# DLRM tower: merging the chunked W1 and Z loads into fewer DMAs, with matching semaphore counts, and tidying the schedule assertions and the gather helper

A Trainium2 kernel in raw Bass, reviewed for correctness before it was run.

## The reference

~~~python
import numpy as np
import jax
import jax.numpy as jnp
def _softmax(x, axis=-1):
    return jax.nn.softmax(x, axis=axis)
def _gelu(x):
    return jax.nn.gelu(x, approximate=True)
def _silu(x):
    return jax.nn.silu(x)
def _sigmoid(x):
    return jax.nn.sigmoid(x)
def _layernorm(x, axis=-1, eps=1e-05):
    m = jnp.mean(x, axis=axis, keepdims=True)
    v = jnp.var(x, axis=axis, keepdims=True)
    return (x - m) / jnp.sqrt(v + eps)
def _scatter_add(tgt, idx, src, axis=0):
    return tgt.at[idx].add(src)
def _segment_sum(src, seg, n):
    return jax.ops.segment_sum(src, seg, n)
kernel_name = 'mk_dlrm_tower_d1_rec_r8_3e0854'
def setup_inputs(seed: int=0):
    np.random.seed(seed)
    _w = jnp.asarray
    def _rec_inputs():
        import jax
        import jax.numpy as jnp
        _tk = jax.random.key(seed)
        dense_ctx = jax.random.normal(jax.random.fold_in(_tk, 190), (2048, 16), jnp.float32)
        ids = jnp.stack([jax.random.randint(jax.random.fold_in(_tk, 200 + f), (2048,), 0, v, jnp.int32) for f, v in enumerate([1250, 12500, 125000, 1250, 1000, 1250, 12500, 12500, 12500, 1250, 1250, 1250, 1000, 12500, 12500, 1250, 1000, 1250, 12500, 1000, 12500, 1250, 1000, 1250, 1250, 1000, 1250])], axis=1)
        tbl_0 = 0.05 * jax.random.normal(jax.random.fold_in(_tk, 500 + 0), (1250, 128), jnp.float32)
        tbl_1 = 0.05 * jax.random.normal(jax.random.fold_in(_tk, 500 + 1), (12500, 128), jnp.float32)
        tbl_2 = 0.05 * jax.random.normal(jax.random.fold_in(_tk, 500 + 2), (125000, 128), jnp.float32)
        tbl_3 = 0.05 * jax.random.normal(jax.random.fold_in(_tk, 500 + 3), (1250, 128), jnp.float32)
        tbl_4 = 0.05 * jax.random.normal(jax.random.fold_in(_tk, 500 + 4), (1000, 128), jnp.float32)
        tbl_5 = 0.05 * jax.random.normal(jax.random.fold_in(_tk, 500 + 5), (1250, 128), jnp.float32)
        tbl_6 = 0.05 * jax.random.normal(jax.random.fold_in(_tk, 500 + 6), (12500, 128), jnp.float32)
        tbl_7 = 0.05 * jax.random.normal(jax.random.fold_in(_tk, 500 + 7), (12500, 128), jnp.float32)
        tbl_8 = 0.05 * jax.random.normal(jax.random.fold_in(_tk, 500 + 8), (12500, 128), jnp.float32)
        tbl_9 = 0.05 * jax.random.normal(jax.random.fold_in(_tk, 500 + 9), (1250, 128), jnp.float32)
        tbl_10 = 0.05 * jax.random.normal(jax.random.fold_in(_tk, 500 + 10), (1250, 128), jnp.float32)
        tbl_11 = 0.05 * jax.random.normal(jax.random.fold_in(_tk, 500 + 11), (1250, 128), jnp.float32)
        tbl_12 = 0.05 * jax.random.normal(jax.random.fold_in(_tk, 500 + 12), (1000, 128), jnp.float32)
        tbl_13 = 0.05 * jax.random.normal(jax.random.fold_in(_tk, 500 + 13), (12500, 128), jnp.float32)
        tbl_14 = 0.05 * jax.random.normal(jax.random.fold_in(_tk, 500 + 14), (12500, 128), jnp.float32)
        tbl_15 = 0.05 * jax.random.normal(jax.random.fold_in(_tk, 500 + 15), (1250, 128), jnp.float32)
        tbl_16 = 0.05 * jax.random.normal(jax.random.fold_in(_tk, 500 + 16), (1000, 128), jnp.float32)
        tbl_17 = 0.05 * jax.random.normal(jax.random.fold_in(_tk, 500 + 17), (1250, 128), jnp.float32)
        tbl_18 = 0.05 * jax.random.normal(jax.random.fold_in(_tk, 500 + 18), (12500, 128), jnp.float32)
        tbl_19 = 0.05 * jax.random.normal(jax.random.fold_in(_tk, 500 + 19), (1000, 128), jnp.float32)
        tbl_20 = 0.05 * jax.random.normal(jax.random.fold_in(_tk, 500 + 20), (12500, 128), jnp.float32)
        tbl_21 = 0.05 * jax.random.normal(jax.random.fold_in(_tk, 500 + 21), (1250, 128), jnp.float32)
        tbl_22 = 0.05 * jax.random.normal(jax.random.fold_in(_tk, 500 + 22), (1000, 128), jnp.float32)
        tbl_23 = 0.05 * jax.random.normal(jax.random.fold_in(_tk, 500 + 23), (1250, 128), jnp.float32)
        tbl_24 = 0.05 * jax.random.normal(jax.random.fold_in(_tk, 500 + 24), (1250, 128), jnp.float32)
        tbl_25 = 0.05 * jax.random.normal(jax.random.fold_in(_tk, 500 + 25), (1000, 128), jnp.float32)
        tbl_26 = 0.05 * jax.random.normal(jax.random.fold_in(_tk, 500 + 26), (1250, 128), jnp.float32)
        _rk = jax.random.fold_in(_tk, 7)
        W_top1 = 0.0521996 * jax.random.normal(jax.random.fold_in(_tk, 801), (367, 512), jnp.float32)
        W_top2 = 0.0441942 * jax.random.normal(jax.random.fold_in(_tk, 802), (512, 256), jnp.float32)
        W_top3 = 0.0625 * jax.random.normal(jax.random.fold_in(_tk, 803), (256, 1), jnp.float32)
        b_top1 = jnp.zeros((512,), jnp.float32)
        b_top2 = jnp.zeros((256,), jnp.float32)
        return (dense_ctx, ids, tbl_0, tbl_1, tbl_2, tbl_3, tbl_4, tbl_5, tbl_6, tbl_7, tbl_8, tbl_9, tbl_10, tbl_11, tbl_12, tbl_13, tbl_14, tbl_15, tbl_16, tbl_17, tbl_18, tbl_19, tbl_20, tbl_21, tbl_22, tbl_23, tbl_24, tbl_25, tbl_26, W_top1, b_top1, W_top2, b_top2, W_top3)
    dense_ctx, ids, tbl_0, tbl_1, tbl_2, tbl_3, tbl_4, tbl_5, tbl_6, tbl_7, tbl_8, tbl_9, tbl_10, tbl_11, tbl_12, tbl_13, tbl_14, tbl_15, tbl_16, tbl_17, tbl_18, tbl_19, tbl_20, tbl_21, tbl_22, tbl_23, tbl_24, tbl_25, tbl_26, W_top1, b_top1, W_top2, b_top2, W_top3 = _rec_inputs()
    def _L0_rec_setup():
        import jax, jax.numpy as jnp
        import numpy as np
        NUM_FEATURES = 27
        EMBED_DIM = 128
        BATCH = 4096
        key = jax.random.key(seed)
        inputs = jax.random.normal(key, (BATCH, NUM_FEATURES, EMBED_DIM), dtype=jnp.float32)
        return {'inputs': inputs}
    _L0_rec_all = _L0_rec_setup()
    _L0_rec_in = {k: v for k, v in _L0_rec_all.items() if k in ()}
    del _L0_rec_all
    return {'dense_ctx': dense_ctx, 'ids': ids, 'tbl_0': tbl_0, 'tbl_1': tbl_1, 'tbl_2': tbl_2, 'tbl_3': tbl_3, 'tbl_4': tbl_4, 'tbl_5': tbl_5, 'tbl_6': tbl_6, 'tbl_7': tbl_7, 'tbl_8': tbl_8, 'tbl_9': tbl_9, 'tbl_10': tbl_10, 'tbl_11': tbl_11, 'tbl_12': tbl_12, 'tbl_13': tbl_13, 'tbl_14': tbl_14, 'tbl_15': tbl_15, 'tbl_16': tbl_16, 'tbl_17': tbl_17, 'tbl_18': tbl_18, 'tbl_19': tbl_19, 'tbl_20': tbl_20, 'tbl_21': tbl_21, 'tbl_22': tbl_22, 'tbl_23': tbl_23, 'tbl_24': tbl_24, 'tbl_25': tbl_25, 'tbl_26': tbl_26, 'W_top1': W_top1, 'b_top1': b_top1, 'W_top2': W_top2, 'b_top2': b_top2, 'W_top3': W_top3}
def reference(dense_ctx, ids, tbl_0, tbl_1, tbl_2, tbl_3, tbl_4, tbl_5, tbl_6, tbl_7, tbl_8, tbl_9, tbl_10, tbl_11, tbl_12, tbl_13, tbl_14, tbl_15, tbl_16, tbl_17, tbl_18, tbl_19, tbl_20, tbl_21, tbl_22, tbl_23, tbl_24, tbl_25, tbl_26, W_top1, b_top1, W_top2, b_top2, W_top3):
    import jax
    import jax.numpy as jnp
    def _L0_rec_ref(inputs):
        import jax, jax.numpy as jnp
        import numpy as np
        NUM_FEATURES = 27
        EMBED_DIM = 128
        BATCH = 4096
        interactions = jnp.einsum('bnd,bmd->bnm', inputs, inputs)
        n = inputs.shape[1]
        i, j = jnp.triu_indices(n, k=1)
        return interactions[:, i, j]
    e = jnp.stack([tbl_0[ids[:, 0]], tbl_1[ids[:, 1]], tbl_2[ids[:, 2]], tbl_3[ids[:, 3]], tbl_4[ids[:, 4]], tbl_5[ids[:, 5]], tbl_6[ids[:, 6]], tbl_7[ids[:, 7]], tbl_8[ids[:, 8]], tbl_9[ids[:, 9]], tbl_10[ids[:, 10]], tbl_11[ids[:, 11]], tbl_12[ids[:, 12]], tbl_13[ids[:, 13]], tbl_14[ids[:, 14]], tbl_15[ids[:, 15]], tbl_16[ids[:, 16]], tbl_17[ids[:, 17]], tbl_18[ids[:, 18]], tbl_19[ids[:, 19]], tbl_20[ids[:, 20]], tbl_21[ids[:, 21]], tbl_22[ids[:, 22]], tbl_23[ids[:, 23]], tbl_24[ids[:, 24]], tbl_25[ids[:, 25]], tbl_26[ids[:, 26]]], axis=1)
    z = _L0_rec_ref(e)
    z = z.reshape(z.shape[0], -1)
    h = jnp.concatenate([z, dense_ctx], axis=1)
    h = jnp.maximum(h @ W_top1 + b_top1, 0.0)
    h = jnp.maximum(h @ W_top2 + b_top2, 0.0)
    y = h @ W_top3
    return y
_drawn_inputs = setup_inputs
def setup_inputs(seed=0):
    import zlib
    import numpy as np
    out = dict(_drawn_inputs(seed))
    spreads = {'b_top1': (0.0, 0.1), 'b_top2': (0.0, 0.1)}
    factors = {}
    for name, (base, spread) in spreads.items():
        noise = np.random.default_rng([zlib.crc32(name.encode()), seed]).standard_normal(out[name].shape)
        drawn = base * np.exp(spread * noise) if base else spread * noise
        out[name] = jnp.asarray(drawn.astype(out[name].dtype))
    for name, factor in factors.items():
        out[name] = (out[name] * factor).astype(out[name].dtype)
    return out
~~~

## The kernel before

This version passed the check below.

~~~python
from contextlib import ExitStack
import concourse.bass as bass
from concourse import mybir
ALU = mybir.AluOpType
ACT = mybir.ActivationFunctionType
F32 = mybir.dt.float32
F32R = mybir.dt.float32r
F16 = mybir.dt.float16
I32 = mybir.dt.int32
P = 128
DMA = 16
SPLIT_ROWS = 125
ONEHOT = (4, 12, 16, 19, 22, 25, 24, 26)
GATHERED = ((0, 1, 4), (5, 1, 4), (9, 1, 3), (13, 1, 3), (17, 3, 3), (18, 3, 2))
def weight_order(F, rows):
    pair = {}
    for i in range(F):
        for j in range(i + 1, F):
            pair[i, j] = len(pair)
    order = [pair[min(i, (i + s) % F), max(i, (i + s) % F)]
             for s in range(F // 2, 0, -1) for i in range(F - 1, -1, -1)]
    return order + list(range(len(pair), rows))
def dlrm_tower(nc, dense_ctx, ids, tables, W1, b1, W2, b2, W3, out):
    batch, F = ids.shape
    D = tables[0].shape[1]
    ND = dense_ctx.shape[1]
    H1, H2 = W1.shape[1], W2.shape[1]
    TILES = batch // P
    UT = 2
    UNITS = TILES // UT
    UB = UT * P
    GROUP = 4
    QP = P // GROUP
    PAIRS = F * (F - 1) // 2
    K1 = -(-(PAIRS + ND) // P)
    C1, C2 = H1 // P, H2 // P
    assert D == P and F <= QP and PAIRS + ND == W1.shape[0] and TILES % UT == 0
    TG = [[f0 + step * n for n in range(count)] for f0, step, count in GATHERED]
    NT = len(TG)
    TH = NT // 2
    assert NT % 2 == 0 and sorted(sum(TG, []) + list(ONEHOT)) == list(range(F))
    slot_of = {f: n for n, f in enumerate(sum(TG, []))}
    EXTRA = ONEHOT[-2:]
    for f in EXTRA:
        slot_of[f] = len(slot_of)
    NF = len(slot_of)
    NO = len(ONEHOT)
    VR = SPLIT_ROWS
    chunks = [tables[f].shape[0] // VR for f in ONEHOT]
    first_chunk = [sum(chunks[:n]) for n in range(NO)]
    CMAX = max(chunks)
    kinds = sorted(set(chunks))
    RP = NO // 2
    CH = CMAX // 2
    assert all(tables[f].shape[0] % (2 * VR) == 0 and tables[f].shape[0] < 2048 for f in ONEHOT)
    assert NO % 4 == 0 and all(chunks[2 * r] == chunks[2 * r + 1] for r in range(RP))
    SG = 4
    NS = P // GROUP // SG
    S = F // 2
    assert F % 2 and S * F == PAIRS
    BLOCKS = ((0, S + 1, 1, F, 0), (S + 1, F, S + 2, F, 0), (S + 1, F, 0, S, 1))
    DRAM_ROWS = F * (S + 2 * F)
    Z_START = F * F - S * F - (F - 1)
    z_parts = [(c, min(P, PAIRS - c * P)) for c in range(K1)]
    dense_row = PAIRS - (K1 - 1) * P
    assert 0 < dense_row and dense_row + ND <= P
    ZD = DMA * (K1 + 1)
    MS = C1 + C2 + 1
    RELUS = C1 + C2
    def steps(line):
        return [(step[0], int(step[1])) for step in line.split()]
    PHASE_A = steps("T0 O0 G0 G1 G2 T1 G3 Z0 G4 O1 G5 T2 G6 G7 O2 C0 T3 O3 C1 O4 T4 O5 C2 T5 O6 Z1 O7 C3")
    PHASE_B = steps("T0 M0 M1 G0 G1 T1 M2 G2 M3 T2 G3 H0 G4 T3 M4 G5 M5 G6 T4 G7 M6 T5 H1")
    LAST_A = steps("T0 O0 G0 G1 G2 T1 G3 Z0 G4 O1 G5 T2 G6 G7 O2 C0 T3 O3 C1 O4 T4 O5 C2 T5 X0 Z1")
    LAST_B = steps("T0 T1 G0 T2 G1 T3 G2 G3 T4 G4 T5 G5 X1 G6 G7")
    FIRST_A = steps("O0 O1 C0 T0 T1 O2 T2 O3 C1 T3 O4 T4 O5 C2 T5 O6 O7 C3")
    FIRST_B = steps("T0 G0 G1 T1 G2 H0 G3 T2 G4 H1 G5 T3 G6 T4 G7 T5")
    HS = (("H", 0), ("H", 1))
    every = sorted([("O", h) for h in range(2 * RP)] + [("T", q) for q in range(NT)] * 2 +
                   [("G", s) for s in range(NS)] + list(HS) +
                   [("C", r) for r in range(RP)])
    TAIL = [(UNITS - 2, m) for m in range(MS - 1)] + [(UNITS - 1, 0), (UNITS - 1, 1), (UNITS - 2, MS - 1)] + \
           [(UNITS - 1, m) for m in range(2, MS)]
    SPLIT_BEFORE = [(UNITS - 2, C1), (UNITS - 2, C1 + 1)]
    assert sorted(FIRST_A + FIRST_B) == every
    no_extra = [step for step in every if step not in (("O", 2 * RP - 2), ("O", 2 * RP - 1), ("C", RP - 1)) + HS]
    assert sorted(LAST_A + LAST_B) == sorted(no_extra + [("G", s) for s in range(NS)] + [("X", 0), ("X", 1), ("Z", 0), ("Z", 1)])
    assert sorted(PHASE_A + PHASE_B) == sorted(every + [("G", s) for s in range(NS)] +
                                               [("M", m) for m in range(MS)] + [("Z", 0), ("Z", 1)])
    with ExitStack() as ctx:
        def sb(name, shape, dt=F32):
            return ctx.enter_context(nc.sbuf_tensor(name, shape, dt))
        def bank(name):
            return ctx.enter_context(nc.psum_tensor(name, [P, 4, P], F32))
        def sem(name):
            return ctx.enter_context(nc.semaphore(name))
        ids_sb = sb("ids_sb", [P, TILES, F], I32)
        idx = sb("idx", [P, UT, F], I32)
        idsT = sb("idsT", [NO, TILES, P], F16)
        wide = sb("wide", [P, TILES * P])
        denseT = wide[0:ND, :].rearrange("d (t p) -> d t p", t=TILES)
        y_sb = wide[QP:QP + 1, :].rearrange("o (p t) -> o p t", t=TILES)
        W1_sb = [sb(f"W1_sb{n}", [P, K1, H1], F32R) for n in range(2)]
        W2_sb = [sb(f"W2_sb{n}", [P, C1, H2], F32R) for n in range(2)]
        W3_sb = [sb(f"W3_sb{n}", [P, C2], F32R) for n in range(2)]
        W3_raw = sb("W3_raw", [P, C2])
        b1_sb = sb("b1_sb", [P, C1])
        b2_sb = sb("b2_sb", [P, C2])
        ident = sb("ident", [P, P])
        number = [sb(f"number{c}", [VR, c], I32) for c in kinds]
        numberf = [sb(f"numberf{c}", [VR, c]) for c in kinds]
        high = sb("high", [VR, sum(chunks), D], F32R)
        low = sb("low", [VR, sum(chunks), D], F32R)
        index = sb("index", [VR, NO, UB], F16)
        onehot = [sb(f"onehot{n}", [VR, 2, CH, UB], F32R) for n in range(2)]
        E = sb("E", [P, NF, D])
        ET = sb("ET", [P, UT, P, QP])
        Gs_all = sb("Gs_all", [P, F, P])
        Gs = [Gs_all[P // UT * u:P // UT * u + F, :, :] for u in range(UT)]
        RAW = F // CH
        raw = [Gs_all[0:VR, n * CH:(n + 1) * CH, :] for n in range(RAW)]
        spread_rows = [nc.dram_tensor(f"spread_rows{u}", [DRAM_ROWS, P], F32, kind="Internal").ap() for u in range(UT)]
        ids_rows = nc.dram_tensor("ids_rows", [UNITS, NO * UB], F16, kind="Internal").ap()
        whole = sb("whole", [P, K1 * H1])
        rows = whole[:, 0:TILES * (QP + ND)].rearrange("p (t c) -> p t c", t=TILES)
        W1_raw = whole[:, :].rearrange("p (c n) -> p c n", c=K1)
        W2_raw = whole[:, 0:C1 * H2].rearrange("p (c n) -> p c n", c=C1)
        Z = whole[:, 0:K1 * UB].rearrange("p (c b) -> p c b", c=K1)
        hidden = whole[:, K1 * UB:(K1 + 2) * UB].rearrange("p (n b) -> p n b", n=2)
        Zs = [sb(f"Zs{n}", [P, K1, UB], F32R) for n in range(2)]
        h1 = [sb(f"h1_{n}", [P, C1, UB], F32R) for n in range(2)]
        h2 = [sb(f"h2_{n}", [P, C2, UB], F32R) for n in range(2)]
        psT = [bank(f"psT{n}") for n in range(2)]
        psG = [bank(f"psG{n}") for n in range(2)]
        psO = [bank(f"psO{n}") for n in range(2)]
        psM = [bank(f"psM{n}") for n in range(2)]
        def flat(b):
            return b[:, :, :].rearrange("p a b -> p (a b)")
        def half(b, n):
            return flat(b)[:, n * UB:(n + 1) * UB]
        ids_landed = sem("ids_landed")
        dense_landed = sem("dense_landed")
        bias_landed = sem("bias_landed")
        cleared = sem("cleared")
        ident_ready = sem("ident_ready")
        numbers_made = sem("numbers_made")
        rows_ready = sem("rows_ready")
        raw_landed = [sem(f"raw_landed{n}") for n in range(RAW)]
        high_ready = sem("high_ready")
        low_ready = sem("low_ready")
        W_landed = [sem(f"W{n}_landed") for n in (1, 2, 3)]
        W_high = sem("W_high")
        W_low = sem("W_low")
        idx_ready = sem("idx_ready")
        gathered = [sem(f"gathered{q}") for q in range(NT)]
        extra_gathered = sem("extra_gathered")
        x_done = sem("x_done")
        x_copied = sem("x_copied")
        slot_free = sem("slot_free")
        rows_t_done = sem("rows_t_done")
        rows_t_dve = sem("rows_t_dve")
        rows_t_act = sem("rows_t_act")
        t_done = sem("t_done")
        et_dve = sem("et_dve")
        et_act = sem("et_act")
        ids_written = sem("ids_written")
        index_landed = sem("index_landed")
        onehot_ready = sem("onehot_ready")
        o_done = sem("o_done")
        o_copied = sem("o_copied")
        g_done = sem("g_done")
        gs_copied = sem("gs_copied")
        rows_landed = [sem(f"rows_landed{u}") for u in range(UT)]
        z_landed = [sem(f"z_landed{u}") for u in range(UT)]
        z_high = sem("z_high")
        z_low = sem("z_low")
        m_done = sem("m_done")
        y_done = sem("y_done")
        relu_done = sem("relu_done")
        relu_low = sem("relu_low")
        y_ready = sem("y_ready")
        out_landed = sem("out_landed")
        block = ctx.enter_context(nc.Block())
        def wait_since(eng, semaphore, count):
            if not (isinstance(count, int) and count <= 0):
                eng.wait_ge(semaphore, count)
        row_banks = [psT[0], psT[1], psG[0], psG[1]]
        o_banks = [psO, psM]
        RG = TILES // 4
        assert RG == len(row_banks)
        QUARTERS = 2 * NO
        def quarter(n):
            table = n // 4 * 2 + n % 2
            count = chunks[table] // 2
            return table, n // 2 % 2 * count, count
        def weight_rows(c):
            return min(P, W1.shape[0] - c * P)
        @block.sync
        def _(sp):
            sp.dma_start(ids_sb[:], ids.rearrange("(p t) f -> p t f", t=TILES)).then_inc(ids_landed, DMA)
            def load_quarter(n):
                table, c0, count = quarter(n)
                if n >= RAW:
                    sp.wait_ge(low_ready, n - RAW + 1)
                sp.dma_start(raw[n % RAW][:, 0:count, :],
                             tables[ONEHOT[table]].rearrange("(p c) d -> p c d", p=VR)[:, c0:c0 + count, :])\
                  .then_inc(raw_landed[n % RAW], DMA)
            load_quarter(0)
            sp.dma_start(rows[:, :, QP:], dense_ctx.rearrange("(p t) f -> p t f", t=TILES)).then_inc(dense_landed, DMA)
            for n in range(1, RAW):
                load_quarter(n)
            with nc.allow_non_contiguous_dma("vectors, once"):
                sp.dma_start(W3_raw[:], W3.rearrange("(c p) n -> p (c n)", p=P)).then_inc(W_landed[2], DMA)
                sp.dma_start(b1_sb[:], b1.rearrange("(c p) -> p c", p=P)).then_inc(bias_landed, DMA)
                sp.dma_start(b2_sb[:], b2.rearrange("(c p) -> p c", p=P)).then_inc(bias_landed, DMA)
            def write_ids(g0, g1):
                sp.wait_ge(rows_t_dve, g1)
                t0, t1 = 4 * g0, 4 * g1
                sp.dma_start(ids_rows[t0 // UT:t1 // UT, :].rearrange("i (k b) -> k i b", k=NO),
                             idsT[:, t0:t1, :].rearrange("k (i u) p -> k i (u p)", u=UT)).then_inc(ids_written, DMA)
            def load_index(i, first=False):
                if not first:
                    sp.wait_ge(onehot_ready, 2 * RP * i)
                sp.dma_start(index[:].rearrange("v k b -> v (k b)"),
                             ids_rows[bass.ds(i, 1), :].to_broadcast([VR, NO * UB])).then_inc(index_landed, DMA)
            write_ids(0, 1)
            sp.wait_ge(ids_written, DMA)
            load_index(0, True)
            write_ids(1, RG)
            for n in range(RAW, QUARTERS):
                load_quarter(n)
            sp.wait_ge(rows_t_dve, RG)
            sp.wait_ge(rows_t_act, RG)
            for c in range(K1):
                n = weight_rows(c)
                sp.dma_start(W1_raw[0:n, c, :], W1[c * P:c * P + n, :]).then_inc(W_landed[0], DMA)
            sp.wait_ge(ids_written, 2 * DMA)
            load_index(1)
            sp.wait_ge(W_low, 1)
            sp.dma_start(W2_raw, W2.rearrange("(c p) n -> p c n", p=P)).then_inc(W_landed[1], DMA)
            sp.wait_ge(W_low, 2)
            def scatter_tile(i, u, first):
                t = UT * i + u
                if not first:
                    sp.wait_ge(z_landed[u], ZD * i)
                sp.wait_ge(gs_copied, NS * t + NS)
                for i0, i1, j0, j1, wrap in BLOCKS:
                    scratch = spread_rows[u]
                    start = F * F - (j1 - 1 - i0 + wrap * F) * F - i0
                    dst = bass.AP(tensor=scratch.tensor, offset=scratch.offset + start * P,
                                  ap=[[(F - 1) * P, i1 - i0], [F * P, j1 - j0], [1, P]])
                    sp.dma_start(dst, Gs[u][i0:i1, F - j1:F - j0, :]).then_inc(rows_landed[u], DMA)
                if not first:
                    sp.wait_ge(z_low, UT * (i - 1) + u + 1)
                sp.dma_start(Z[dense_row:dense_row + ND, K1 - 1, u * P:(u + 1) * P], denseT[:, bass.ts(t, 1), :])\
                  .then_inc(z_landed[u], DMA)
                sp.wait_ge(rows_landed[u], DMA * len(BLOCKS) * (i + 1))
                for c, n in z_parts:
                    start = Z_START + c * P
                    sp.dma_start(Z[0:n, c, u * P:(u + 1) * P], spread_rows[u][start:start + n, :])\
                      .then_inc(z_landed[u], DMA)
            for u in range(UT):
                scatter_tile(0, u, True)
            with sp.Fori(1, UNITS - 1) as i:
                load_index(i + 1)
                for u in range(UT):
                    scatter_tile(i, u, False)
            for u in range(UT):
                scatter_tile(UNITS - 1, u, False)
            sp.wait_ge(y_ready, UNITS)
            sp.dma_start(out.rearrange("b o -> o b"), y_sb.rearrange("o p t -> o (p t)")).then_inc(out_landed, DMA)
            sp.wait_ge(out_landed, DMA)
        @block.gpsimd
        def _(pool):
            def gather_tile(i, u, first, last_unit=False):
                t = UT * i + u
                if isinstance(i, int) and i == 0:
                    pool.wait_ge(ids_landed, DMA)
                    tile_ids = ids_sb[:, u, :]
                else:
                    pool.wait_ge(idx_ready, t + 1 - UT)
                    tile_ids = idx[:, u, :]
                pool.sem_inc(slot_free, 1)
                for q, group in enumerate(TG):
                    if not first:
                        pool.wait_ge(t_done, NT * (t - 1) + q + 1)
                        pool.sem_inc(slot_free, 1)
                    for f in group:
                        pool.indirect_dma_start(
                            E[:, slot_of[f], :], None, tables[f],
                            bass.IndirectOffsetOnAxis(ap=tile_ids[:, f:f + 1], axis=0),
                        ).then_inc(gathered[q], DMA)
                if last_unit:
                    if u:
                        pool.wait_ge(x_done, u)
                        pool.sem_inc(slot_free, 1)
                    for f in EXTRA:
                        pool.indirect_dma_start(
                            E[:, slot_of[f], :], None, tables[f],
                            bass.IndirectOffsetOnAxis(ap=tile_ids[:, f:f + 1], axis=0),
                        ).then_inc(extra_gathered, DMA)
            pool.memset(ident[:], 0.0).then_inc(cleared, 1)
            pool.wait_ge(cleared, 1)
            pool.affine_select(out=ident[:], in_=ident[:], compare_op=ALU.not_equal, fill=1.0, base=0,
                               pattern=[[-1, P]], channel_multiplier=1).then_inc(ident_ready, 1)
            for n, c in enumerate(kinds):
                pool.iota(number[n][:], pattern=[[1, c]], base=0, channel_multiplier=c).then_inc(numbers_made, 1)
            gather_tile(0, 0, True)
            gather_tile(0, 1, False)
            with pool.Fori(1, UNITS - 1) as i:
                for u in range(UT):
                    gather_tile(i, u, False)
            for u in range(UT):
                gather_tile(UNITS - 1, u, False, last_unit=True)
        @block.tensor
        def _(pe):
            pe.wait_ge(ident_ready, 1)
            pe.wait_ge(rows_ready, 1)
            pe.wait_ge(dense_landed, DMA)
            for g in range(RG):
                for n in range(4):
                    last = pe.transpose(row_banks[g][0:QP + ND, n, :], rows[:, 4 * g + n, :], ident[:])
                last.then_inc(rows_t_done, 1)
            def T(i, u, q, first):
                t = UT * i + u
                pe.wait_ge(gathered[q], DMA * len(TG[q]) * (t + 1))
                if q >= 2 or not first:
                    pe.wait_ge(et_act if q % 2 else et_dve, TH * t + q // 2)
                else:
                    pe.wait_ge(rows_t_dve, RG)
                    pe.wait_ge(rows_t_act, RG)
                for n, f in enumerate(TG[q]):
                    last = pe.transpose(psT[q % 2][:, n, :], E[:, slot_of[f], :], ident[:])
                last.then_inc(t_done, 1)
            def X(u):
                pe.wait_ge(extra_gathered, DMA * len(EXTRA) * (u + 1))
                pe.wait_ge(o_copied, RP * (UNITS - 1) + 2)
                for n, f in enumerate(EXTRA):
                    last = pe.transpose(psM[u][:, n, :], E[:, slot_of[f], :], ident[:])
                last.then_inc(x_done, 1)
            def O(i, h, first):
                n = 2 * RP * i + h
                r = h // 2
                banks = o_banks[r % 2]
                pe.wait_ge(onehot_ready, n + 1)
                if first:
                    pe.wait_ge(low_ready, 2 * h + 2)
                if h % 2 == 0:
                    wait_since(pe, o_copied, RP * i + r - 1)
                    if r == 0:
                        wait_since(pe, relu_done, RELUS * (i - 1))
                    if r == 1:
                        wait_since(pe, y_ready, i - 1)
                count = chunks[2 * r] // 2
                for k in range(2):
                    table = 2 * r + k
                    for c in range(count):
                        chunk = first_chunk[table] + count * (h % 2) + c
                        for part in (high, low):
                            last = pe.matmul(half(banks[k], 0), part[:, chunk, :], onehot[h % 2][:, k, c, :],
                                             start=(h % 2 == 0 and c == 0 and part is high),
                                             stop=(h % 2 == 1 and c == count - 1 and part is low))
                last.then_inc(o_done, 1)
            def G(i, u, s, first=False, last_unit=False):
                t = UT * i + u
                if s == 0:
                    pe.wait_ge(et_dve, TH * t + TH)
                    pe.wait_ge(et_act, TH * t + TH)
                    if last_unit:
                        pe.wait_ge(o_copied, RP * i + RP - 1)
                        pe.wait_ge(x_copied, u + 1)
                    else:
                        pe.wait_ge(o_copied, RP * i + RP)
                if not (first and s < 2):
                    pe.wait_ge(gs_copied, NS * t + s - 1)
                for m in range(SG):
                    b = GROUP * (s * SG + m)
                    stationary = ET[:, u, b:b + GROUP, :].rearrange("d b f -> d (b f)")
                    moving = ET[:, u, b:b + GROUP, 0:F]
                    last = pe.matmul(flat(psG[s % 2])[:, m * GROUP * F:(m + 1) * GROUP * F],
                                     stationary, moving, start=True, stop=True)
                last.then_inc(g_done, 1)
            def products(out_, weights, values, begins, ends):
                for w, v in ((0, 0), (0, 1), (1, 0)):
                    last = pe.matmul(out_, weights(w), values(v), start=(begins and (w, v) == (0, 0)),
                                     stop=(ends and (w, v) == (1, 0)))
                return last
            def M(i, m, tail=False):
                if m == 0:
                    pe.wait_ge(z_low, UT * i + UT)
                    pe.wait_ge(o_copied, RP * (UNITS if tail else i + 2) - 1)
                if m >= 2 or (tail and i == UNITS - 1):
                    pe.wait_ge(relu_done, RELUS * i + m - 1)
                if m < C1:
                    for c in range(K1):
                        n = weight_rows(c)
                        last = products(half(psO[m % 2], 0), lambda w: W1_sb[w][0:n, c, m * P:(m + 1) * P],
                                        lambda v: Zs[v][0:n, c, :], c == 0, c == K1 - 1)
                elif m < C1 + C2:
                    for c in range(C1):
                        if m == C1:
                            pe.wait_ge(relu_low, RELUS * i + c + 1)
                        last = products(half(psO[m % 2], 0), lambda w: W2_sb[w][:, c, (m - C1) * P:(m - C1 + 1) * P],
                                        lambda v: h1[v][:, c, :], c == 0, c == C1 - 1)
                else:
                    if tail:
                        pe.wait_ge(x_copied, UT)
                        pe.wait_ge(y_ready, i)
                    else:
                        pe.wait_ge(o_copied, RP * (i + 2))
                    for c in range(C2):
                        pe.wait_ge(relu_low, RELUS * i + C1 + c + 1)
                        last = products(half(psM[0], 0)[0:1, :], lambda w: W3_sb[w][:, c:c + 1],
                                        lambda v: h2[v][:, c, :], c == 0, c == C2 - 1)
                last.then_inc(m_done if m < RELUS else y_done, 1)
            def unit(i, first=False, last_unit=False):
                for step, n in FIRST_A if first else LAST_A if last_unit else PHASE_A:
                    if step == "T":
                        T(i, 0, n, first)
                    elif step == "X":
                        X(0)
                    elif step == "O":
                        O(i, n, first)
                    elif step == "G":
                        G(i - 1, 1, n)
                for step, n in FIRST_B if first else LAST_B if last_unit else PHASE_B:
                    if step == "T":
                        T(i, 1, n, False)
                    elif step == "X":
                        X(1)
                    elif step == "G":
                        G(i, 0, n, first, last_unit)
                    elif step == "M":
                        M(i - 1, n)
            unit(0, first=True)
            pe.wait_ge(W_low, 3)
            unit(1)
            with pe.Fori(2, UNITS - 1) as i:
                unit(i)
            unit(UNITS - 1, last_unit=True)
            for s in range(NS):
                G(UNITS - 1, 1, s, last_unit=True)
            for i, m in TAIL:
                M(i, m, tail=True)
        z_pieces = [(slice(0, K1 - 1), P), (slice(K1 - 1, K1), weight_rows(K1 - 1))]
        weight_parts = [
            [(W1_raw, W1_sb, lambda w, cs=cs, n=n: w[0:n, cs, :]) for cs, n in z_pieces],
            [(W2_raw, W2_sb, lambda w: w[:, :, :])],
            [(W3_raw, W3_sb, lambda w: w[:, :])],
        ]
        def copy_et(eng, copy, i, u, q, first, done):
            t = UT * i + u
            f0, step, count = GATHERED[q]
            eng.wait_ge(t_done, NT * t + q + 1)
            if not first:
                eng.wait_ge(g_done, NS * (t - UT) + NS)
            dst = ET[:, u, :, f0:f0 + step * (count - 1) + 1:step].rearrange("d p f -> d f p")
            copy(dst, psT[q % 2][:, 0:count, :]).then_inc(done, 1)
        def copy_gs(act, i, u, s):
            t = UT * i + u
            if s == 0:
                wait_since(act, rows_landed[u], DMA * len(BLOCKS) * i)
            act.wait_ge(g_done, NS * t + s + 1)
            for g in range(GROUP):
                block = flat(psG[s % 2])[QP * g:QP * g + F, g * F:]
                src = bass.AP(tensor=block.tensor, offset=block.offset + F - 1,
                              ap=[list(block.ap[0]), [GROUP * F, SG], [-1, F]])
                dst = Gs[u][:, :, s * SG * GROUP:(s + 1) * SG * GROUP]\
                    .rearrange("i j (n c) -> i n j c", c=GROUP)[:, :, :, g]
                last = act.copy(dst, src)
            last.then_inc(gs_copied, 1)
        @block.vector
        def _(dve):
            dve.memset(rows[:, :, NO:QP], 0.0)
            dve.wait_ge(ids_landed, DMA)
            for r in range(RP):
                f0, f1 = ONEHOT[2 * r:2 * r + 2]
                last = dve.tensor_copy(rows[:, :, 2 * r:2 * r + 2], ids_sb[:, :, f0:f1 + 1:f1 - f0])
            last.then_inc(rows_ready, 1)
            dve.memset(ET[:, :, :, F:], 0.0)
            dve.wait_ge(numbers_made, len(kinds))
            for n in range(len(kinds)):
                last = dve.tensor_copy(numberf[n][:], number[n][:])
            last.then_inc(numbers_made, 1)
            for g in range(RG):
                dve.wait_ge(rows_t_done, g + 1)
                dve.tensor_copy(idsT[:, 4 * g:4 * g + 4, :], row_banks[g][0:NO, :, :]).then_inc(rows_t_dve, 1)
            def split_low(n):
                table, c0, count = quarter(n)
                c0 += first_chunk[table]
                dve.wait_ge(high_ready, n + 1)
                dve.tensor_tensor(low[:, c0:c0 + count, :], raw[n % RAW][:, 0:count, :],
                                  high[:, c0:c0 + count, :].bitcast(F32), ALU.subtract).then_inc(low_ready, 1)
            def H(i, h, first=False):
                n = 2 * RP * i + h
                r = h // 2
                dve.wait_ge(index_landed, DMA * i + DMA)
                if not first:
                    dve.wait_ge(o_done, n - 1)
                count = chunks[2 * r] // 2
                numbers = numberf[kinds.index(chunks[2 * r])]
                for c in range(count):
                    v = count * (h % 2) + c
                    last = dve.tensor_scalar(onehot[h % 2][:, :, c, :], index[:, 2 * r:2 * r + 2, :],
                                             numbers[:, v:v + 1], None, ALU.is_equal)
                last.then_inc(onehot_ready, 1)
            def split_weights_low(n):
                for raw_w, parts, shape in weight_parts[n]:
                    dve.wait_ge(W_high, n + 1)
                    last = dve.tensor_tensor(shape(parts[1]), shape(raw_w), shape(parts[0]).bitcast(F32), ALU.subtract)
                last.then_inc(W_low, 1)
            def split_z_low(i, u):
                dve.wait_ge(z_high, UT * i + u + 1)
                at = slice(u * P, (u + 1) * P)
                for cs, n in z_pieces:
                    last = dve.tensor_tensor(Zs[1][0:n, cs, at], Z[0:n, cs, at], Zs[0][0:n, cs, at].bitcast(F32),
                                             ALU.subtract)
                last.then_inc(z_low, 1)
            def hidden_low(i, m):
                h, n = (h1, m) if m < C1 else (h2, m - C1)
                dve.wait_ge(relu_done, RELUS * i + m + 1)
                dve.tensor_tensor(h[1][:, n, :], hidden[:, m % 2, :], h[0][:, n, :].bitcast(F32), ALU.subtract)\
                   .then_inc(relu_low, 1)
            dve.wait_ge(numbers_made, len(kinds) + 1)
            for h in range(2):
                split_low(2 * h)
                split_low(2 * h + 1)
                H(0, h, True)
            def unit(i, first=False, last_unit=False):
                for step, n in FIRST_A if first else LAST_A if last_unit else PHASE_A:
                    if step == "T" and n % 2 == 0:
                        copy_et(dve, dve.tensor_copy, i, 0, n, first, et_dve)
                    elif step == "X":
                        copy_extra(0)
                    elif step == "T" and n == NT - 1:
                        next_indices(i, 0, last_unit)
                    elif step == "O" and n + 2 < 2 * RP - 2 * last_unit:
                        if first:
                            split_low(2 * n + 4)
                            split_low(2 * n + 5)
                        H(i, n + 2)
                    elif step == "Z":
                        split_z_low(i - 1, n)
                if first:
                    split_weights_low(0)
                for step, n in FIRST_B if first else LAST_B if last_unit else PHASE_B:
                    if step == "T" and n % 2 == 0:
                        copy_et(dve, dve.tensor_copy, i, 1, n, first, et_dve)
                    elif step == "X":
                        copy_extra(1)
                    elif step == "T" and n == NT - 1:
                        next_indices(i, 1, last_unit)
                    elif step == "H":
                        H(i + 1, n)
                    elif step == "M":
                        if n < RELUS:
                            hidden_low(i - 1, n)
                        else:
                            write_y(i - 1)
                if first:
                    split_weights_low(1)
                    split_weights_low(2)
            def copy_extra(u):
                dve.wait_ge(x_done, u + 1)
                dve.wait_ge(g_done, NS * UT * (UNITS - 1))
                f0, f1 = EXTRA
                dve.tensor_copy(ET[:, u, :, f0:f1 + 1:f1 - f0].rearrange("d p f -> d f p"), psM[u][:, 0:2, :])\
                   .then_inc(x_copied, 1)
            def next_indices(i, u, last_unit):
                if not last_unit:
                    dve.wait_ge(t_done, NT * (UT * i + u) + NT)
                    dve.tensor_copy(idx[:, u:u + 1, :], ids_sb[:, bass.ts(UT * (i + 1) + u, 1), :])\
                       .then_inc(idx_ready, 1)
            def write_y(i):
                dve.wait_ge(y_done, i + 1)
                dve.tensor_copy(y_sb[:, :, bass.ds(UT * i, UT)].rearrange("o p t -> o t p"),
                                half(psM[0], 0)[0:1, :].rearrange("o (t p) -> o t p", t=UT)).then_inc(y_ready, 1)
            unit(0, first=True)
            unit(1)
            with dve.Fori(2, UNITS - 1) as i:
                unit(i)
            unit(UNITS - 1, last_unit=True)
            for i, m in TAIL:
                if (i, m) in SPLIT_BEFORE:
                    split_z_low(UNITS - 1, SPLIT_BEFORE.index((i, m)))
                if m < RELUS:
                    hidden_low(i, m)
                else:
                    write_y(i)
        @block.scalar
        def _(act):
            def split_high(n):
                table, c0, count = quarter(n)
                c0 += first_chunk[table]
                act.wait_ge(raw_landed[n % RAW], DMA * (n // RAW + 1))
                act.copy(high[:, c0:c0 + count, :], raw[n % RAW][:, 0:count, :]).then_inc(high_ready, 1)
            def copy_o(i, r, first):
                act.wait_ge(o_done, 2 * RP * i + 2 * r + 2)
                if not first:
                    act.wait_ge(g_done, NS * UT * i)
                for k in range(2):
                    last = act.copy(ET[:, :, :, ONEHOT[2 * r + k]],
                                    half(o_banks[r % 2][k], 0).rearrange("d (u p) -> d u p", u=UT))
                last.then_inc(o_copied, 1)
            def relu(i, m):
                act.wait_ge(m_done, RELUS * i + m + 1)
                wait_since(act, relu_low, RELUS * i + m - 1)
                h, n, b = (h1, m, b1_sb) if m < C1 else (h2, m - C1, b2_sb)
                act.activation(h[0][:, n, :], half(psO[m % 2], 0), ACT.Relu, bias=b[:, n:n + 1])
                act.activation(hidden[:, m % 2, :], half(psO[m % 2], 0), ACT.Relu, bias=b[:, n:n + 1]).then_inc(relu_done, 1)
            def split_weights_high(n):
                act.wait_ge(W_landed[n], DMA * (K1 if n == 0 else 1))
                for raw_w, parts, shape in weight_parts[n]:
                    last = act.copy(shape(parts[0]), shape(raw_w))
                last.then_inc(W_high, 1)
            def split_z_high(i, u):
                act.wait_ge(z_landed[u], ZD * i + ZD)
                wait_since(act, m_done, RELUS * (i - 1) + C1)
                at = slice(u * P, (u + 1) * P)
                for cs, n in z_pieces:
                    last = act.copy(Zs[0][0:n, cs, at], Z[0:n, cs, at])
                last.then_inc(z_high, 1)
            split_high(0)
            split_high(1)
            for g in range(RG):
                act.wait_ge(rows_t_done, g + 1)
                act.copy(denseT[:, 4 * g:4 * g + 4, :], row_banks[g][QP:QP + ND, :, :]).then_inc(rows_t_act, 1)
            split_high(2)
            split_high(3)
            def unit(i, first=False, last_unit=False):
                for step, n in FIRST_A if first else LAST_A if last_unit else PHASE_A:
                    if step == "T" and n % 2:
                        copy_et(act, act.copy, i, 0, n, first, et_act)
                    elif step == "O" and first and n + 2 < 2 * RP:
                        split_high(2 * n + 4)
                        split_high(2 * n + 5)
                    elif step == "C":
                        copy_o(i, n, first)
                    elif step == "Z":
                        split_z_high(i - 1, n)
                    elif step == "G":
                        copy_gs(act, i - 1, 1, n)
                if first:
                    split_weights_high(0)
                for step, n in FIRST_B if first else LAST_B if last_unit else PHASE_B:
                    if step == "T" and n % 2:
                        copy_et(act, act.copy, i, 1, n, first, et_act)
                    elif step == "G":
                        copy_gs(act, i, 0, n)
                    elif step == "M" and n < RELUS:
                        relu(i - 1, n)
            unit(0, first=True)
            split_weights_high(1)
            split_weights_high(2)
            act.wait_ge(bias_landed, 2 * DMA)
            unit(1)
            with act.Fori(2, UNITS - 1) as i:
                unit(i)
            unit(UNITS - 1, last_unit=True)
            for s in range(NS):
                copy_gs(act, UNITS - 1, 1, s)
            for i, m in TAIL:
                if (i, m) in SPLIT_BEFORE:
                    split_z_high(UNITS - 1, SPLIT_BEFORE.index((i, m)))
                if m < RELUS:
                    relu(i, m)
def kernel(**inputs):
    import numpy as np
    import concourse.bacc as bacc
    from concourse.bass_utils import run_bass_kernel_spmd
    nc = bacc.Bacc("TRN2", target_bir_lowering=False, num_devices=1)
    arrays, aps = {}, {}
    for name, value in inputs.items():
        if name == "W_top1":
            value = np.asarray(value)[weight_order(inputs["ids"].shape[1], value.shape[0])]
        arrays[f"in_{name}"] = np.ascontiguousarray(value)
        a = arrays[f"in_{name}"]
        aps[name] = nc.dram_tensor(f"in_{name}", a.shape, mybir.dt.from_np(a.dtype), kind="ExternalInput").ap()
    batch, features = inputs["ids"].shape
    out = nc.dram_tensor("y_out", (batch, 1), F32, kind="ExternalOutput").ap()
    dlrm_tower(nc, aps["dense_ctx"], aps["ids"], [aps[f"tbl_{f}"] for f in range(features)],
               aps["W_top1"], aps["b_top1"], aps["W_top2"], aps["b_top2"], aps["W_top3"], out)
    result = run_bass_kernel_spmd(nc, [arrays], core_ids=[0])
    return result.results[0]["y_out"]
~~~

## The change

The change loads the full 128-row chunks of `W1` with one strided DMA and the ragged last chunk with a second. It does the same when the interaction rows are read back from `spread_rows` into `Z`. The semaphore counts that wait for these loads shrink to match: `ZD` becomes three DMAs per tile and the `W1` wait becomes two. The step-list assertions are rebuilt from a small `count_off` helper, and `gather_tile` takes an explicit `first_unit` flag; both keep the schedule as it was.

~~~diff
--- before.py
+++ after.py
@@ -60,12 +60,11 @@
     assert F % 2 and S * F == PAIRS
     BLOCKS = ((0, S + 1, 1, F, 0), (S + 1, F, S + 2, F, 0), (S + 1, F, 0, S, 1))
     DRAM_ROWS = F * (S + 2 * F)
     Z_START = F * F - S * F - (F - 1)
-    z_parts = [(c, min(P, PAIRS - c * P)) for c in range(K1)]
     dense_row = PAIRS - (K1 - 1) * P
     assert 0 < dense_row and dense_row + ND <= P
-    ZD = DMA * (K1 + 1)
+    ZD = 3 * DMA
     MS = C1 + C2 + 1
     RELUS = C1 + C2
     def steps(line):
         return [(step[0], int(step[1])) for step in line.split()]
@@ -74,20 +73,19 @@
     LAST_A = steps("T0 O0 G0 G1 G2 T1 G3 Z0 G4 O1 G5 T2 G6 G7 O2 C0 T3 O3 C1 O4 T4 O5 C2 T5 X0 Z1")
     LAST_B = steps("T0 T1 G0 T2 G1 T3 G2 G3 T4 G4 T5 G5 X1 G6 G7")
     FIRST_A = steps("O0 O1 C0 T0 T1 O2 T2 O3 C1 T3 O4 T4 O5 C2 T5 O6 O7 C3")
     FIRST_B = steps("T0 G0 G1 T1 G2 H0 G3 T2 G4 H1 G5 T3 G6 T4 G7 T5")
-    HS = (("H", 0), ("H", 1))
-    every = sorted([("O", h) for h in range(2 * RP)] + [("T", q) for q in range(NT)] * 2 +
-                   [("G", s) for s in range(NS)] + list(HS) +
-                   [("C", r) for r in range(RP)])
     TAIL = [(UNITS - 2, m) for m in range(MS - 1)] + [(UNITS - 1, 0), (UNITS - 1, 1), (UNITS - 2, MS - 1)] + \
            [(UNITS - 1, m) for m in range(2, MS)]
     SPLIT_BEFORE = [(UNITS - 2, C1), (UNITS - 2, C1 + 1)]
-    assert sorted(FIRST_A + FIRST_B) == every
-    no_extra = [step for step in every if step not in (("O", 2 * RP - 2), ("O", 2 * RP - 1), ("C", RP - 1)) + HS]
-    assert sorted(LAST_A + LAST_B) == sorted(no_extra + [("G", s) for s in range(NS)] + [("X", 0), ("X", 1), ("Z", 0), ("Z", 1)])
-    assert sorted(PHASE_A + PHASE_B) == sorted(every + [("G", s) for s in range(NS)] +
-                                               [("M", m) for m in range(MS)] + [("Z", 0), ("Z", 1)])
+    def count_off(name, count):
+        return [(name, n) for n in range(count)]
+    g_steps, z_steps = count_off("G", NS), count_off("Z", UT)
+    of_first = 2 * count_off("T", NT) + count_off("O", 2 * RP) + count_off("C", RP) + g_steps + count_off("H", 2)
+    of_last = 2 * count_off("T", NT) + count_off("O", 2 * RP - 2) + count_off("C", RP - 1) + 2 * g_steps + z_steps
+    assert sorted(FIRST_A + FIRST_B) == sorted(of_first)
+    assert sorted(PHASE_A + PHASE_B) == sorted(of_first + g_steps + z_steps + count_off("M", MS))
+    assert sorted(LAST_A + LAST_B) == sorted(of_last + count_off("X", UT))
     with ExitStack() as ctx:
         def sb(name, shape, dt=F32):
             return ctx.enter_context(nc.sbuf_tensor(name, shape, dt))
         def bank(name):
@@ -230,11 +228,12 @@
             for n in range(RAW, QUARTERS):
                 load_quarter(n)
             sp.wait_ge(rows_t_dve, RG)
             sp.wait_ge(rows_t_act, RG)
-            for c in range(K1):
-                n = weight_rows(c)
-                sp.dma_start(W1_raw[0:n, c, :], W1[c * P:c * P + n, :]).then_inc(W_landed[0], DMA)
+            last_chunk = (K1 - 1) * P
+            sp.dma_start(W1_raw[:, 0:K1 - 1, :], W1[0:last_chunk, :].rearrange("(c p) n -> p c n", p=P))\
+              .then_inc(W_landed[0], DMA)
+            sp.dma_start(W1_raw[0:weight_rows(K1 - 1), K1 - 1, :], W1[last_chunk:, :]).then_inc(W_landed[0], DMA)
             sp.wait_ge(ids_written, 2 * DMA)
             load_index(1)
             sp.wait_ge(W_low, 1)
             sp.dma_start(W2_raw, W2.rearrange("(c p) n -> p c n", p=P)).then_inc(W_landed[1], DMA)
@@ -254,12 +253,14 @@
                     sp.wait_ge(z_low, UT * (i - 1) + u + 1)
                 sp.dma_start(Z[dense_row:dense_row + ND, K1 - 1, u * P:(u + 1) * P], denseT[:, bass.ts(t, 1), :])\
                   .then_inc(z_landed[u], DMA)
                 sp.wait_ge(rows_landed[u], DMA * len(BLOCKS) * (i + 1))
-                for c, n in z_parts:
-                    start = Z_START + c * P
-                    sp.dma_start(Z[0:n, c, u * P:(u + 1) * P], spread_rows[u][start:start + n, :])\
-                      .then_inc(z_landed[u], DMA)
+                last_chunk = Z_START + (K1 - 1) * P
+                sp.dma_start(Z[:, 0:K1 - 1, u * P:(u + 1) * P],
+                             spread_rows[u][Z_START:last_chunk, :].rearrange("(c p) b -> p c b", p=P))\
+                  .then_inc(z_landed[u], DMA)
+                sp.dma_start(Z[0:dense_row, K1 - 1, u * P:(u + 1) * P],
+                             spread_rows[u][last_chunk:last_chunk + dense_row, :]).then_inc(z_landed[u], DMA)
             for u in range(UT):
                 scatter_tile(0, u, True)
             with sp.Fori(1, UNITS - 1) as i:
                 load_index(i + 1)
@@ -271,11 +272,12 @@
             sp.dma_start(out.rearrange("b o -> o b"), y_sb.rearrange("o p t -> o (p t)")).then_inc(out_landed, DMA)
             sp.wait_ge(out_landed, DMA)
         @block.gpsimd
         def _(pool):
-            def gather_tile(i, u, first, last_unit=False):
+            def gather_tile(i, u, first_unit=False, last_unit=False):
                 t = UT * i + u
-                if isinstance(i, int) and i == 0:
+                first = first_unit and u == 0
+                if first_unit:
                     pool.wait_ge(ids_landed, DMA)
                     tile_ids = ids_sb[:, u, :]
                 else:
                     pool.wait_ge(idx_ready, t + 1 - UT)
@@ -304,15 +306,15 @@
             pool.affine_select(out=ident[:], in_=ident[:], compare_op=ALU.not_equal, fill=1.0, base=0,
                                pattern=[[-1, P]], channel_multiplier=1).then_inc(ident_ready, 1)
             for n, c in enumerate(kinds):
                 pool.iota(number[n][:], pattern=[[1, c]], base=0, channel_multiplier=c).then_inc(numbers_made, 1)
-            gather_tile(0, 0, True)
-            gather_tile(0, 1, False)
+            for u in range(UT):
+                gather_tile(0, u, first_unit=True)
             with pool.Fori(1, UNITS - 1) as i:
                 for u in range(UT):
-                    gather_tile(i, u, False)
+                    gather_tile(i, u)
             for u in range(UT):
-                gather_tile(UNITS - 1, u, False, last_unit=True)
+                gather_tile(UNITS - 1, u, last_unit=True)
         @block.tensor
         def _(pe):
             pe.wait_ge(ident_ready, 1)
             pe.wait_ge(rows_ready, 1)
@@ -348,9 +350,9 @@
                 if h % 2 == 0:
                     wait_since(pe, o_copied, RP * i + r - 1)
                     if r == 0:
                         wait_since(pe, relu_done, RELUS * (i - 1))
-                    if r == 1:
+                    elif r == 1:
                         wait_since(pe, y_ready, i - 1)
                 count = chunks[2 * r] // 2
                 for k in range(2):
                     table = 2 * r + k
@@ -606,11 +608,12 @@
                 act.wait_ge(m_done, RELUS * i + m + 1)
                 wait_since(act, relu_low, RELUS * i + m - 1)
                 h, n, b = (h1, m, b1_sb) if m < C1 else (h2, m - C1, b2_sb)
                 act.activation(h[0][:, n, :], half(psO[m % 2], 0), ACT.Relu, bias=b[:, n:n + 1])
-                act.activation(hidden[:, m % 2, :], half(psO[m % 2], 0), ACT.Relu, bias=b[:, n:n + 1]).then_inc(relu_done, 1)
+                act.activation(hidden[:, m % 2, :], half(psO[m % 2], 0), ACT.Relu, bias=b[:, n:n + 1])\
+                   .then_inc(relu_done, 1)
             def split_weights_high(n):
-                act.wait_ge(W_landed[n], DMA * (K1 if n == 0 else 1))
+                act.wait_ge(W_landed[n], DMA * (2 if n == 0 else 1))
                 for raw_w, parts, shape in weight_parts[n]:
                     last = act.copy(shape(parts[0]), shape(raw_w))
                 last.then_inc(W_high, 1)
             def split_z_high(i, u):
~~~

## The check

The check is the build for the chip, then a run in the instruction-level simulator with its race detector on. The run must end, and the outputs must be finite and agree with the reference within bounds. The ways it can end:

A. it passes
B. a data race: two accesses to the same memory (SBUF, PSUM or DRAM) that nothing orders, a PSUM bank conflict among them
C. a semaphore race: a wait that different increments can meet, or an increment or clear that is not ordered with a wait and can change what the wait sees
D. deadlock or hang: instructions wait on each other for ever, whether the build finds the cycle, the simulator stops, or the run times out
E. NaN or inf turns up in an output or on the way
F. wrong values: finite, but they differ from the reference by more than the check allows
G. a read of memory that was never written or still holds another tile's data, or an access out of bounds
H. the build refuses the kernel: no space, an operand or instruction that the hardware rules do not allow, or a check of the builder such as low-precision accumulation
I. the chip stops the program with an error

## The review, before the run

Sizes used below: F=27, PAIRS=351, K1=3, C1=4, C2=2, UNITS=8, UT=2, `dense_row`=95, `Z_START`=729-351-26=352.

**Z load, counts.** Per tile, SP now issues three DMAs on `z_landed[u]`: the dense rows, chunks 0 and 1 together, and the last chunk. That makes 48 per unit, and `ZD = 3 * DMA` is 48.
- ACT waits `ZD * i + ZD`. For the last unit this is 48·7+48=384, exactly the total of 8·48.
- SP waits `z_landed[u], ZD * i` before overwriting `spread_rows[u]`. Unit i's increments are issued only after that wait, so no later increment can satisfy it early.
- Every wait asks for the full sum of everything issued. This fits the Trainium skill's "DMA: Bandwidth & Descriptors" page, where only the complete 16 per transfer means the data has landed.

**Z load, shapes.** `spread_rows[u][Z_START:last_chunk, :]` is rows 352 to 607. Rearranged as `"(c p) b -> p c b"` it is [128, 2, 128], with row c·128+p going to partition p of chunk c, as in the old loop. The tail is rows 608 to 702, 95 rows into `Z[0:dense_row, K1 - 1, ...]`. It does not overlap the dense rows at partitions 95 to 110. The destination steps partitions only through dim 0. The row set matches the old one, so no unwritten DRAM row is newly read.

**Z load, reuse.** The dense DMA and both row DMAs still follow `sp.wait_ge(z_low, UT * (i - 1) + u + 1)`. DVE reaches that count only after ACT's `z_high`, so both readers of the old `Z` are finished. The row reads still follow the full `rows_landed[u]` count.

The merged write for u=1 covers columns 128–255 and 384–511. It interleaves with ACT's read of u=0 columns 0–127 and 256–383. The bytes are disjoint. ACT's two-chunk read was already interleaved with the u=1 DMAs in the passing version, so a coarse overlap test would have fired there.

**W1 load.** `W1[0:last_chunk, :]` is 256 rows, viewed as [128, 2, 512], into `W1_raw[:, 0:K1 - 1, :]` of the same shape. The second DMA moves 111 rows, equal to `weight_rows(2)`. The `W2` load already uses the same pattern. The only waiter on `W_landed[0]` now asks for `DMA * (2 if n == 0 else 1)`, which is 32 for two DMAs. The overwrite of `rows` inside `whole` is still behind `rows_t_dve` and `rows_t_act` at `RG`. `W2_raw` still waits for `W_low` 1, and the first `Z` for `W_low` 2.

**Names.** `z_parts`, `HS`, `every` and `no_extra` have no remaining use. `last_chunk` is assigned both in the sync body and inside `scatter_tile`, so each scope has its own local. `weight_rows` is defined before the sync block.

**Assertions.**
- First: two sets of T0–5, O0–7, C0–3, G0–7, H0–1. `FIRST_A + FIRST_B` has exactly these.
- Steady: that plus a second G0–7, Z0–1 and M0–6. `PHASE_A + PHASE_B` matches.
- Last: two T sets, O0–5, C0–2, two G sets, Z0–1 and X0–1. `LAST_A + LAST_B` matches.

**Gather.** `first = first_unit and u == 0` is true only for tile 0. Tile 1 still takes `ids_sb` and waits `t_done` at q+1. Looped and last units still take `idx` behind `idx_ready`. Increments and waits are unchanged.

**Others.** `elif r == 1` is equivalent because the two tests exclude each other. The `relu` edit is only a line break. PSUM use, matmul flags, one-hot buffers and numerics are untouched.

The place that deserves the least trust is the merged `Z` DMA with its lowered `ZD`. A wrong count there would hang, or let ACT read early. The arithmetic closes in both directions.

Chances: A 95%, B 1.5%, C 0.5%, D 1%, E 0.3%, F 0.5%, G 0.4%, H 0.7%, I 0.1%.

Forecast: A

## The result

The version passed the check.

## Which parts matter

Each of these was run through the same check:

- the change without its part at lines 234 to 236 (from `for c in range(K1):`) of the kernel before: failed with a semaphore race ("SemaphoreRace: Activation (I-2916) waits for semaphore $114 W1_landed >= 32, which can be met by SP (I-92) (incremented it to 16), SP (I-93) (incremented it to 32) and also by SP (I-93) (incremented it to 32), SP (I-94) (incremented it to 48): on hardware the wait may pass after either.")
- the change without its part at lines 352 to 612 (from `if r == 1:`) of the kernel before: deadlocked ("DeadlockException: Deadlock detected! / simulate(): machine quiescent with 52 timeline(s) still parked — deadlock: /   core 0 I-2440: parked on SemWait { wait: SyncWait { sync_type: semaphore, id: 117, ant_name: Some("W_high"), wait_mode: sem_ge_imm, wait_value: Some(1), wait_reg: None }, receive_overhead_ns: 7 }")

## Why

The riskiest places are the semaphores whose number of DMAs changed, `W_landed[0]` and the two of `z_landed`. Each needs the count in the wait to equal the count issued.

**W1.** SP now issues two DMAs on `W_landed[0]`, so the sum is 32. The only waiter is ACT in `split_weights_high(0)`, with `DMA * (2 if n == 0 else 1)`, which is also 32. The two ablations test both sides of that equality.

- With the old loop kept, SP issues `K1` = 3 DMAs against a wait for 32. The checker reports a semaphore race: the wait can be met by I-92 with I-93, or by I-93 with I-94. Nothing then shows that all three chunks have landed.
- With the ACT part left out, its wait stays at `DMA * K1` = 48 while only 32 is ever issued. In code order, ACT reaches `split_weights_high(0)` after the `FIRST_A` loop, and DVE reaches `split_weights_low(0)` at the same point of its own unit 0. ACT waits for a third DMA that no engine issues, so it never increments `W_high`. The printed instruction is parked on `W_high` at 1, and the only such wait is DVE's `dve.wait_ge(W_high, n + 1)`. By the code, SP then stops at `sp.wait_ge(W_low, 1)`. The root is a missing increment rather than a cycle. That part also holds the `elif` and a line break in `relu`, neither of which alters behaviour.

**Z.** Per tile SP issues three DMAs on `z_landed[u]`: the dense rows, chunks 0 and 1 together, and the 95-row tail. `ZD = 3 * DMA` is 48. ACT waits for `ZD * i + ZD`, and SP waits for `ZD * i` before it issues unit i's increments, so one unit's increments cannot stand in for another's. Over 8 units the sum is 384, and the last ACT wait asks for 384.

Had `ZD` stayed at 64 with three DMAs, ACT would wait for 64 on unit 0's rows while SP's next increments of `z_landed[u]`, in unit 1, stand behind its own wait for 64. By the code SP would stop even earlier, in `load_index(i + 1)`, whose `onehot_ready` wait for 16 DVE cannot meet while it waits for `z_high`. Four DMAs against 48 would repeat the W1 race. Neither was run.

**Bytes moved.** `Z_START` is 352. Rows 352 to 607 go through `"(c p) b -> p c b"`, so row c·128+p lands on partition p of chunk c. The tail, rows 608 to 702, fills partitions 0 to 94, below the dense rows at 95 to 110. Swapping the order to `(p c)` would keep every shape legal and permute the rows against `W1`; this was not run. For W1 the split is 256 rows plus 111, and the same `(c p)` form already loads `W2`.

**Reuse of the buffers.** The dense DMA still waits for `z_low`, which follows both readers of the old `Z`. The row reads still wait for the full `rows_landed[u]`. `W1_raw` still waits for `rows_t_dve` and `rows_t_act` at `RG`.

**Assertions and gather.** The rebuilt lists match the unchanged step strings, as the finished build confirms. `first_unit and u == 0` is true only for tile 0, as before.

**Not settled.** No run isolates the Z merge, the assertions or the gather edit; for these only the passing run and the code speak.

## On a chip

By the Trainium skill's DMA page a transfer has landed only when its full 16 has arrived, and every wait on the merged loads asks for the whole sum issued so far, so these waits rely on no intermediate semaphore value on silicon. Whether the fewer, larger transfers are faster on a chip is open: nothing shown measures it.

## The review in hindsight

The forecast was right. The step that decided it was pairing each reduced DMA count with its wait: "The only waiter on `W_landed[0]` now asks for `DMA * (2 if n == 0 else 1)`, which is 32 for two DMAs", and for Z the check that unit i's increments are issued only after SP's `ZD * i` wait. The ablations support the W1 half directly, since changing either side alone fails.

The row arithmetic, 352 to 607 and 608 to 702, closed another way the merge could have gone wrong.

One point could be sharper. The review put the least trust in the Z count and said a wrong one "would hang, or let ACT read early". On the W1 twin, the too-small wait was reported as a semaphore race. A race of that kind is a likely report for a too-small wait on the Z side too, though that was not run.

## What to carry to other kernels

When several DMAs that increment one semaphore are merged, recount every wait on that semaphore together with the issue side. Here a wait below the issued sum was a semaphore race and a wait above it was a deadlock that showed on a later semaphore, `W_high`. When the parked wait looks innocent, walk back to the engine that should increment it and see what that engine waits for.
